# A change to a kernel

A Trainium2 kernel in Tile. Each change is traced through the code before it is run; then its result is given, and at the end why.

## The kernel

This version passes the check below.

~~~python
from contextlib import ExitStack
import numpy as np
import concourse.bass as bass
import concourse.tile as tile
from concourse import mybir
from concourse.masks import make_identity
from concourse._compat import with_exitstack
F32 = mybir.dt.float32
AF = mybir.ActivationFunctionType
ALU = mybir.AluOpType
AX = mybir.AxisListType
P = 128
S = 56
C = 128
WS = 7
SS = 3
SE = S + SS
NH = 4
HD = C // NH
WT = WS * WS
NWR = S // WS
RT = WS * S
NT = S * S
NM = 32
FF = 512
NF = FF // P
TC = 2 * S
NCH = NT // TC
NG = NT // (8 * S)
GT = 8 * S
NL = 4 * S
JP = 64
HB = 512
HALVES = (slice(0, P // 2), slice(P // 2, P))
SQRT_S = float(np.sqrt(float(S)))
QS = HD ** (-0.5)
FF_GROUPS = (HB, HB, HB, HB, HB, 320, 256)
FF_AT = (8, 9, 10, 12, 13, 14, 15)
PW = JP + WT
CONV_BEGIN = NWR + 3
@with_exitstack
def swin_fourier_kernel(
    ctx: ExitStack,
    tc: tile.TileContext,
    x: bass.AP,
    rpb_rev: bass.AP,
    w_qkv_t: bass.AP,
    w_proj_t: bass.AP,
    b_proj: bass.AP,
    w0: bass.AP,
    w1: bass.AP,
    W1: bass.AP,
    b1: bass.AP,
    W2: bass.AP,
    b2: bass.AP,
    shift_mask: bass.AP,
    group_avg: bass.AP,
    dct: bass.AP,
    idct_w: bass.AP,
    idct_h: bass.AP,
    out: bass.AP,
):
    nc = tc.nc
    NB = x.shape[0]
    const = ctx.enter_context(tc.tile_pool(name="const", bufs=1))
    big = ctx.enter_context(tc.tile_pool(name="big", bufs=1))
    work = ctx.enter_context(tc.tile_pool(name="work", bufs=2))
    small = ctx.enter_context(tc.tile_pool(name="small", bufs=2))
    psum = ctx.enter_context(tc.tile_pool(name="psum", bufs=2, space=bass.MemoryType.PSUM))
    dram = ctx.enter_context(tc.tile_pool(name="dram", bufs=2, space=bass.MemoryType.DRAM))
    def bank(tag, bufs):
        return psum.tile([P, HB], F32, tag=tag, name=tag, bufs=bufs)
    def attn_bank():
        return bank("pa", 4)
    def conv_bank():
        return bank("pc", 4)
    def chunks_of(t, b, n0, n1):
        tok = t[b].rearrange("h w c -> (h w) c")
        wrap = (S - SS) // 2
        if n0 < wrap:
            e = min(n1, wrap)
            part = tok[SS * S + n0 * TC : SS * S + e * TC].rearrange("(n p) c -> p n c", p=TC)
            yield n0, e, slice(0, TC), part
        if n0 <= wrap < n1:
            yield wrap, wrap + 1, slice(0, S), t[b, S - 1].unsqueeze(1)
            yield wrap, wrap + 1, slice(S, TC), t[b, 0].unsqueeze(1)
        if n1 > wrap + 1:
            a = max(n0, wrap + 1)
            t0 = (2 * a + SS) % S * S
            part = tok[t0 : t0 + (n1 - a) * TC].rearrange("(n p) c -> p n c", p=TC)
            yield a, n1, slice(0, TC), part
    def halved(dst, lhsT, rhs, start=True, stop=True):
        for p in range(0, dst.shape[0], P // 2):
            ps = slice(p, min(p + P // 2, dst.shape[0]))
            nc.tensor.matmul(dst[ps], lhsT=lhsT[:, ps], rhs=rhs, start=start, stop=stop)
    def load_part(t, b, k):
        h = NCH // 2
        for a, e, p, src in chunks_of(x, b, k * h, (k + 1) * h):
            nc.sync.dma_start(t[p, a:e], src)
    def load_image(b, parts=2):
        t = big.tile([TC, NCH, C], F32, tag="xl", name="xl", bufs=2)
        for k in range(parts):
            load_part(t, b, k)
        return t
    xls = {0: load_image(0)}
    FIRST = ("gavg", "wqkv", "bproj")
    def const_load(shape, src, name):
        t = const.tile(shape, F32, tag=name, name=name)
        (nc.scalar if name in FIRST else nc.sync).dma_start(t, src)
        return t
    ident = const.tile([P, P], F32, tag="ident", name="ident")
    make_identity(nc, ident)
    ident_x = const.tile([TC, 2, SE], F32, tag="ident_x", name="ident_x")
    for r in range(2):
        nc.vector.tensor_copy(ident_x[:, r, :S], ident[:TC, r * S : (r + 1) * S])
        nc.vector.tensor_copy(ident_x[:, r, S:], ident[:TC, r * S : r * S + SS])
    gavg = const_load([P, P], group_avg, "gavg")
    wqkv = const_load([P, 3 * C], w_qkv_t, "wqkv")
    wproj = const_load([P, C], w_proj_t, "wproj")
    bproj = const_load([TC, C], b_proj.partition_broadcast(TC), "bproj")
    rpb = work.tile([P, 4, C], F32, tag="zT", name="rpb").rearrange("p n c -> p (n c)")
    rpb = rpb[:, : NH * WT].rearrange("p (h y x) -> p h y x", h=NH, y=WS)
    nc.vector.memset(rpb, 0.0)
    span = 2 * WS - 1
    with nc.allow_non_contiguous_dma(reason="relative position bias, once"):
        cols = work.tile([P, 4, C], F32, tag="zT", name="rpb_cols").rearrange("p n c -> p (n c)")
        cols = cols[:WS, : NH * span * WS].rearrange("p (h y x) -> p h y x", h=NH, y=span)
        for ix in range(WS):
            src = bass.AP(
                rpb_rev.tensor, rpb_rev.offset + WS - 1 - ix, [[span, NH * span], [1, WS]]
            )
            (nc.scalar if ix % 2 else nc.sync).dma_start(
                cols[ix : ix + 1].rearrange("p h y x -> p (h y) x"), src.unsqueeze(0)
            )
        for iy in range(WS):
            nc.sync.dma_start(
                rpb[iy * WS : (iy + 1) * WS], cols[:, :, WS - 1 - iy : span - iy]
            )
    nc.sync.dma_start(rpb[JP : JP + WT], rpb[0:WT])
    mask_sb = work.tile([P, 4, C], F32, tag="sq", name="mask", bufs=1).rearrange("p n c -> p (n c)")
    mask_sb = mask_sb[:, : 4 * WT].rearrange("p (r k j) -> p r k j", r=2, k=2)
    nc.vector.memset(mask_sb, 0.0)
    for hh in range(2):
        rows = slice(hh * JP, hh * JP + WT)
        for k, src in enumerate((shift_mask[:, 0, 0:WT], shift_mask[:, 2, JP : JP + WT])):
            nc.sync.dma_start(mask_sb[rows, :, k], src.rearrange("r p j -> p r j"))
    NP = NWR // 2
    bm = const.tile([P, 2, 2, NP, 2, WT], F32, tag="bm", name="bm")
    nc.gpsimd.memset(bm, 0.0)
    rpb_f = rpb.rearrange("p (t u) y x -> p t u (y x)", u=2)
    def bias_and_mask(r):
        for t in range(2):
            for half in range(2):
                rows = slice(half * JP, half * JP + WT)
                for k, p0, p1 in ((0, 0, NP - half), (1, NP - half, NP)):
                    for p in range(p0, p1):
                        nc.vector.tensor_tensor(
                            bm[rows, r, t, p],
                            rpb_f[rows, t],
                            mask_sb[rows, r, k].unsqueeze(1).to_broadcast([WT, 2, WT]),
                            ALU.add,
                        )
    bias_and_mask(0)
    dct_w = const_load([TC, 2 * NM], dct, "dct_w")
    dct_h = const.tile([TC, 2 * NM], F32, tag="dct_h", name="dct_h")
    for r in range(0, TC, S):
        nc.sync.dma_start(dct_h[r : r + S - SS], dct[r + SS : r + S])
        nc.sync.dma_start(dct_h[r + S - SS : r + S], dct[r : r + SS])
    idctw = const.tile([P, 2 * S], F32, tag="idctw", name="idctw")
    idcth = const.tile([P, S, 2], F32, tag="idcth", name="idcth")
    with nc.allow_non_contiguous_dma(reason="constant, once"):
        for blk in range(8):
            li = blk // 4
            ls = slice(blk * NM // 2, (blk + 1) * NM // 2)
            modes = slice(blk // 2 * NM + blk % 2, (blk // 2 + 1) * NM, 2)
            nc.sync.dma_start(idctw[ls], idct_w[modes, li * 2 * S : (li + 1) * 2 * S])
            src = idct_h.rearrange("p (h r) -> p h r", r=4)[modes, :, 2 * li : 2 * li + 2]
            nc.sync.dma_start(idcth[ls, : S - SS], src[:, SS:])
            nc.sync.dma_start(idcth[ls, S - SS :], src[:, :SS])
    idcth = idcth.rearrange("p h r -> p (h r)")
    if NB > 1:
        xls[1] = load_image(1)
    w1sb = const_load([P, NM, C], w1, "w1sb")
    w0sb = const_load([P, NM, C], w0, "w0sb")
    wff1 = const_load([P, FF], W1, "wff1")
    b1sb = const_load([P, NF], b1.rearrange("(f p) -> p f", p=P), "b1sb")
    wff2 = const_load([P, NF, C], W2.rearrange("(f p) o -> p f o", p=P), "wff2")
    b2sb = const_load([P, C], b2.partition_broadcast(P), "b2sb")
    mhalf = const.tile([P, 1], F32, tag="mhalf", name="mhalf")
    nc.gpsimd.memset(mhalf, -0.5)
    gmean = const.tile([TC, P], F32, tag="gmean", name="gmean")
    nc.gpsimd.memset(gmean, 1.0 / (4 * NT))
    k_sb = big.tile([P, 2, NWR, WT], F32, tag="k", name="k")
    heads = const.tile([P, 2], F32, tag="heads", name="heads")
    nc.vector.memset(heads, 0.0)
    for h in range(NH):
        nc.vector.memset(heads[h * HD : (h + 1) * HD, h % 2 : h % 2 + 1], 1.0)
    q_sb = big.tile([P, RT + JP - WT], F32, tag="q", name="q")
    nc.gpsimd.memset(q_sb, 0.0)
    v_sb, a_sb = [], []
    for i in range(3):
        v_sb.append(big.tile([P, NWR // 2, C], F32, tag=f"v{i}", name=f"v{i}"))
        a_sb.append(big.tile([P, NH, NP, JP], F32, tag=f"a{i}", name=f"a{i}"))
        nc.gpsimd.memset(a_sb[i], 0.0)
    class Image:
        pass
    def image_begin(b):
        im = Image()
        im.b = b
        im.half = b not in xls
        im.x = load_image(b, 1) if im.half else xls.pop(b)
        im.xw, im.aT = {}, {}
        im.st = small.tile([P, NWR, 6], F32, tag="st0", name="st0", bufs=2)
        im.part = small.tile([TC, 2, C // 4, NWR], F32, tag="part", name="part", bufs=1)
        im.scr = dram.tile([S, S, C], F32, tag="scr", name="scr", bufs=2)
        return im
    def image_groups(im, i):
        pt = [attn_bank(), attn_bank()]
        pts = [
            p[:, : n * S].rearrange("p (j r s) -> p j r s", r=n, s=WS) for p, n in zip(pt, (8, 6))
        ]
        for c in range(7):
            nc.tensor.transpose(
                pts[c // 4][:, :, 2 * (c % 4) : 2 * (c % 4) + 2],
                im.x[:, WS * i // 2 + c],
                ident_x[:, :, SS:].rearrange("p r (j s) -> p j r s", s=WS),
            )
        for k in range(2):
            im.xw[i + k] = big.tile([P, RT + JP - WT], F32, tag="xw", name="xw", bufs=10)
            nc.gpsimd.memset(im.xw[i + k][:, RT:], 0.0)
            xw = im.xw[i + k][:, :RT]
            dst = xw.rearrange("p (j r s) -> p j r s", r=WS, s=WS)
            if k:
                nc.scalar.copy(dst[:, :, 0], pts[0][:, :, WS])
                nc.scalar.copy(
                    dst[:, :, 1:].rearrange("p j r s -> p j (r s)"),
                    pts[1].rearrange("p j r s -> p j (r s)"),
                )
            else:
                nc.scalar.copy(
                    dst.rearrange("p j r s -> p j (r s)"),
                    pts[0][:, :, :WS].rearrange("p j r s -> p j (r s)"),
                )
            nc.vector.bn_stats(im.st[:, i + k], xw)
        if im.b:
            image_bias(im, i)
    def image_bias(im, i):
        n0, n1 = WS * i // 2, WS * (i + 2) // 2
        for a, e in ((n0, n0 + 4), (n0 + 4, n1)):
            piece = im.x[:, a:e]
            nc.gpsimd.tensor_tensor(
                piece, piece, bproj.unsqueeze(1).to_broadcast([TC, e - a, C]), ALU.add
            )
    stat = const.tile([P, C // 4], F32, tag="stat", name="stat")
    nc.vector.memset(stat, 0.0)
    def image_norm(im):
        GR = C // 16
        def average(out, src):
            sums = small.tile([P, GR], F32, tag="gsums", name="gsums", bufs=2)
            nc.vector.tensor_reduce(
                sums, src.rearrange("p (g c) -> p g c", c=4), axis=AX.X, op=ALU.add
            )
            nc.vector.tensor_scalar(
                out.rearrange("p (g c) -> p g c", c=4),
                sums.unsqueeze(2).to_broadcast([P, GR, 4]),
                0.25,
                None,
                ALU.mult,
            )
        yield
        nc.vector.bn_aggr(stat[:, 0:2], im.st)
        turned = small.tile([P, 32], F32, tag="turned", name="turned", bufs=2)
        nc.vector.transpose(turned, stat)
        mean = small.tile([P, 2, 32], F32, tag="gmeans", name="gmeans", bufs=2)
        average(mean[:, 0], turned)
        nc.vector.tensor_tensor(turned, turned, mean[:, 0], ALU.subtract)
        nc.vector.tensor_tensor(turned, turned, turned, ALU.mult)
        average(mean[:, 1], turned)
        back = small.tile([P, 2, 32], F32, tag="back", name="back", bufs=2)
        nc.vector.transpose(
            back.rearrange("p k c -> p (k c)"), mean.rearrange("p k c -> p (k c)")
        )
        gm = back[:, 0, 0:1]
        nc.vector.tensor_scalar(im.xw[0][:, RT : RT + 1], gm, -1.0, None, ALU.mult)
        ve = small.tile([P, 1], F32, tag="ve", name="ve")
        nc.vector.scalar_tensor_tensor(
            out=ve, in0=back[:, 0, 1:2], scalar=1e-5, in1=back[:, 1, 0:1], op0=ALU.add, op1=ALU.add
        )
        rstd = small.tile([P, 1], F32, tag="rstd0", name="rstd0")
        nc.gpsimd.tensor_tensor(rstd, ve, mhalf, ALU.pow)
        im.w = work.tile([P, 3 * C], F32, tag="wn", name="wn")
        yield
        nb = small.tile([P, 1], F32, tag="nb0", name="nb0")
        nc.vector.scalar_tensor_tensor(
            out=nb, in0=gm, scalar=-1.0, in1=rstd, op0=ALU.mult, op1=ALU.mult
        )
        nc.scalar.mul(im.w, wqkv, rstd)
        yield
        pb = attn_bank()
        halved(pb[:, 0:1], wqkv[:, 2 * C :], nb)
        im.bias = small.tile([P, 5], F32, tag="bqkv", name="bqkv")
        nc.vector.tensor_copy(im.bias[:, 2:3], pb[:, 0:1])
        yield
    def attn_qk(im, i, first):
        n = RT if i else RT + 1
        q, src = q_sb, im.xw[i][:, :n]
        pq = attn_bank()
        halved(pq[:, :n], im.w[:, 0:C], src)
        if i == 0:
            nc.scalar.mul(im.bias[:, 0:1], pq[:, RT:n], QS)
        nc.scalar.activation(
            q[:, :RT], pq[:, :RT], AF.Identity, bias=im.bias[:, 0:1], scale=QS
        )
        pk = attn_bank()
        halved(pk[:, :n], im.w[:, C : 2 * C], src)
        if i == 0:
            for u in range(2):
                nc.scalar.mul(im.bias[:, 3 + u : 4 + u], pk[:, RT:n], heads[:, u : u + 1])
        pk3 = pk[:, :RT].rearrange("p (w j) -> p w j", j=WT)
        nc.scalar.activation(
            k_sb[:, 0], pk3, AF.Identity, bias=im.bias[:, 3:4], scale=heads[:, 0:1]
        )
        if first:
            nc.scalar.activation(
                k_sb[:, 1], pk3, AF.Identity, bias=im.bias[:, 4:5], scale=heads[:, 1:2]
            )
        else:
            nc.vector.tensor_scalar(
                k_sb[:, 1], pk3, heads[:, 1:2], im.bias[:, 4:5], ALU.mult, ALU.add
            )
    def attn_v(im, i, r):
        pv = attn_bank()
        for w in (0, 2, 1, 3, 4, 6, 5, 7):
            hs = HALVES[w // 2 % 2]
            j = w // 4 * 2 + w % 2
            nc.tensor.matmul(
                pv[hs, j * C : (j + 1) * C],
                lhsT=im.xw[i][:, w * WT : w * WT + JP],
                rhs=im.w[:, 2 * C : 3 * C],
                start=True,
                stop=True,
            )
        nc.scalar.copy(v_sb[r % 3].rearrange("j p c -> j (p c)"), pv)
    def attn_scores(im, i, r):
        q, a = q_sb, a_sb[r % 3]
        ps = [attn_bank(), attn_bank()]
        for pr in range(NP):
            for hp in range(2):
                cs = HALVES[hp]
                for e in range(2):
                    w = 2 * pr + e
                    nc.tensor.matmul(
                        ps[hp][HALVES[e], pr * 2 * WT : (pr + 1) * 2 * WT],
                        lhsT=q[cs, w * WT : w * WT + JP],
                        rhs=k_sb[cs, :, w],
                        start=True,
                        stop=True,
                    )
        for hp in range(2):
            nc.vector.tensor_tensor(
                a[:, 2 * hp : 2 * hp + 2, :, 0:WT].rearrange("p u w j -> p w u j"),
                ps[hp][:, :RT].rearrange("p (w u j) -> p w u j", u=2, j=WT),
                bm[:, i // (NWR - 1), hp],
                ALU.add,
            )
    def attn_max(r):
        a3 = a_sb[r % 3].rearrange("p t w j -> p (t w) j")[:, :, 0:WT]
        mx = small.tile([P, 2 * NWR], F32, tag="mx", name="mx")
        nc.vector.tensor_reduce(mx, a3, axis=AX.X, op=ALU.max)
        nc.gpsimd.tensor_tensor(
            a3, a3, mx.unsqueeze(2).to_broadcast([P, 2 * NWR, WT]), ALU.subtract
        )
    def attn_exp(r):
        a3 = a_sb[r % 3].rearrange("p t w j -> p (t w) j")[:, :, 0:WT]
        nc.scalar.activation(a3, a3, AF.Exp)
    def attn_divide(r):
        a3 = a_sb[r % 3].rearrange("p t w j -> p (t w) j")[:, :, 0:WT]
        sm = small.tile([P, 2 * NWR], F32, tag="sm", name="sm")
        nc.vector.tensor_reduce(sm, a3, axis=AX.X, op=ALU.add)
        rs = small.tile([P, 2 * NWR], F32, tag="rs", name="rs")
        nc.vector.reciprocal(rs, sm)
        nc.gpsimd.tensor_tensor(
            a3, a3, rs.unsqueeze(2).to_broadcast([P, 2 * NWR, WT]), ALU.mult
        )
    def attn_transpose(im, i, r):
        a = a_sb[r % 3]
        im.aT[i] = []
        for hf in range(2):
            pt = attn_bank()
            for h in range(NH):
                nc.tensor.transpose(
                    pt[:PW, h * P : h * P + PW],
                    a[:PW, h, 2 * hf : 2 * hf + 2].rearrange("p w j -> p (w j)")[:, :PW],
                    ident[:PW, :PW],
                )
            aT = work.tile([P, 4, P], F32, tag="aT", name="aT", bufs=4)
            src = pt[:PW].rearrange("p (m x) -> p m x", x=P)[:, :, :PW]
            if hf:
                nc.scalar.copy(aT[:PW, :, :PW], src)
            else:
                nc.vector.tensor_copy(aT[:PW, :, :PW], src)
            im.aT[i].append(aT)
    def attn_values(im, i, r):
        v = v_sb[r % 3]
        po = [attn_bank(), attn_bank()]
        HALF = RT // 2
        po4 = [p[:, :HALF].rearrange("p (r n s) -> p n r s", r=WS, s=WS) for p in po]
        for f in range(2):
            for e in range(2):
                for h in range(NH):
                    for u in range(2):
                        ks = slice(u * JP, u * JP + WT)
                        nc.tensor.matmul(
                            po4[u][h * HD : (h + 1) * HD, 2 * f + e],
                            lhsT=v[ks, 2 * f + e, h * HD : (h + 1) * HD],
                            rhs=im.aT[i][f][ks, h, e * JP : e * JP + WT],
                            start=True,
                            stop=True,
                        )
        if i % 2 == 0:
            im.oT = work.tile([P, 2 * RT], F32, tag="oT", name="oT")
        oT = im.oT
        oTr = oT[:, i % 2 * RT : (i % 2 + 1) * RT].rearrange("p (r x) -> p r x", x=S)
        for u in range(2):
            src = po[u][:, :HALF].rearrange("p (r f x) -> p r f x", r=WS, f=2)
            x0 = SS + u * 2 * WS
            if not u:
                dst = bass.AP(
                    oTr.tensor, oTr[:, :, x0:].offset, [oTr.ap[0], [S, WS], [4 * WS, 2], [1, 2 * WS]]
                )
                parts = [(dst, src)]
            else:
                n = S - 4 * WS - x0
                parts = [
                    (oTr[:, :, x0 : x0 + 2 * WS], src[:, :, 0]),
                    (oTr[:, :, S - n : S], src[:, :, 1, :n]),
                    (oTr[:, :, 0:SS], src[:, :, 1, n:]),
                ]
            for d, f in parts:
                if u:
                    nc.vector.tensor_scalar(d, f, im.bias[:, 2:3], None, ALU.add)
                else:
                    nc.scalar.activation(d, f, AF.Identity, bias=im.bias[:, 2:3])
    def attn_project(im, i):
        oT = im.oT
        n0, n1 = WS * i // 2, WS * (i + 1) // 2
        base = i // 2 * WS
        pp = attn_bank()
        for n in range(n0, n1):
            halved(
                pp[:TC, (n - n0) * C : (n - n0 + 1) * C],
                oT[:, (n - base) * TC : (n - base + 1) * TC],
                wproj,
            )
        piece = im.x[:, n0:n1]
        nc.vector.tensor_tensor(
            piece,
            pp[:TC, : (n1 - n0) * C].rearrange("p (n c) -> p n c", c=C),
            piece,
            ALU.add,
        )
        nc.sync.dma_start(
            im.scr[2 * n0 : 2 * n1].rearrange("(n r) w c -> (r w) n c", r=2), piece
        )
    def attn_sums(im, i):
        n0, n1 = WS * i // 2, WS * (i + 1) // 2
        piece = im.x[:, n0:n1]
        nc.vector.tensor_reduce(
            im.part[:, 0, :, i],
            piece.rearrange("p n (g c) -> p g n c", c=4),
            axis=AX.XY,
            op=ALU.add,
        )
        yield
        sq = work.tile([P, 4, C], F32, tag="sq", name="sq", bufs=1)[:TC, : n1 - n0]
        nc.scalar.activation(sq, piece, AF.Square)
        nc.vector.tensor_reduce(
            im.part[:, 1, :, i],
            sq.rearrange("p n (g c) -> p g n c", c=4),
            axis=AX.XY,
            op=ALU.add,
        )
        yield
    def fourier_stats(im):
        tot = small.tile([TC, 2, C // 4], F32, tag="tot", name="tot")
        nc.vector.tensor_reduce(
            tot.rearrange("p k g -> p (k g)"),
            im.part.rearrange("p k g i -> p (k g) i")[:, :, : NWR - 1],
            axis=AX.X,
            op=ALU.add,
        )
        yield
        pg = attn_bank()
        rows = (tot, im.part[:, :, :, NWR - 1])
        for k, t in enumerate(rows):
            t = t.rearrange("p k g -> p (k g)")
            halved(pg[:, : C // 2], gmean, t, start=(k == 0), stop=(k == 1))
        own = small.tile([P, 2, C // 4], F32, tag="own", name="own", bufs=1)
        nc.vector.scalar_tensor_tensor(
            out=own,
            in0=pg[:, : C // 2].rearrange("p (k g) -> p k g", k=2),
            scalar=4.0,
            in1=gavg.rearrange("p (g c) -> p g c", c=4)[:, :, 0]
            .unsqueeze(1)
            .to_broadcast([P, 2, C // 4]),
            op0=ALU.mult,
            op1=ALU.mult,
        )
        ms = small.tile([P, 2], F32, tag="ms", name="ms")
        nc.vector.tensor_reduce(ms, own, axis=AX.X, op=ALU.add)
        nm2 = small.tile([P, 1], F32, tag="nm2", name="nm2")
        nc.vector.scalar_tensor_tensor(
            out=nm2, in0=ms[:, 0:1], scalar=-1.0, in1=ms[:, 0:1], op0=ALU.mult, op1=ALU.mult
        )
        ve = small.tile([P, 1], F32, tag="ve1", name="ve1")
        nc.vector.scalar_tensor_tensor(
            out=ve, in0=nm2, scalar=1e-5, in1=ms[:, 1:2], op0=ALU.add, op1=ALU.add
        )
        rstd = small.tile([P, 1], F32, tag="rstd1", name="rstd1")
        nc.gpsimd.tensor_tensor(rstd, ve, mhalf, ALU.pow)
        shift = small.tile([P, 1], F32, tag="shift", name="shift")
        nc.vector.scalar_tensor_tensor(
            out=shift, in0=ms[:, 0:1], scalar=-SQRT_S, in1=rstd, op0=ALU.mult, op1=ALU.mult
        )
        im.rstd, im.shift = rstd, shift
        im.zT, im.zscr = {}, {}
        yield
    CH = 7
    def transform(im, width, g):
        if g == 0:
            y = big.tile([P, NM * S + JP - S], F32, tag="y", name="y", bufs=2)
            nc.gpsimd.memset(y[:, NM * S :], 0.0)
            if width:
                im.yw = y
            else:
                im.yh = y
        y = im.yw if width else im.yh
        if width:
            tok = im.x[:, CH * g : CH * (g + 1)]
        else:
            tok = im.cols.pop(g)
        dct_sb = dct_w if width else dct_h
        py = conv_bank()
        for c in range(CH):
            for hs in HALVES:
                nc.tensor.matmul(
                    py[hs, c * 2 * NM : (c + 1) * 2 * NM],
                    lhsT=tok[:, c, hs],
                    rhs=dct_sb,
                    start=True,
                    stop=True,
                )
        y = y[:, : NM * S].rearrange("p (k s) -> p k s", s=S)
        nc.scalar.mul(
            y[:, :, 2 * CH * g : 2 * CH * (g + 1)].rearrange("p k (n r) -> p k n r", r=2),
            py[:, : 2 * CH * NM].rearrange("p (n k r) -> p k n r", k=NM, r=2),
            im.rstd,
        )
        if g == NCH // CH - 1:
            nc.scalar.activation(y[:, 0], y[:, 0], AF.Identity, bias=im.shift)
    def load_columns(im, g):
        t = work.tile([TC, CH, C], F32, tag="htok", name="htok", bufs=2)
        src = im.scr.rearrange("h (n r) c -> r h n c", r=2)
        for r in range(2):
            nc.sync.dma_start(t[r * S : (r + 1) * S], src[r, :, CH * g : CH * (g + 1)])
        im.cols[g] = t
    def mix(im, width, g):
        y, wmix = (im.yw, w0sb) if width else (im.yh, w1sb)
        if g == 0:
            im.zscr[width] = dram.tile([S, 2, NM // 2, C], F32, tag="zscr", name="zscr", bufs=3)
        pz = conv_bank()
        for c in range(4):
            for u in range(2):
                k = 8 * g + 2 * c + u
                nc.tensor.matmul(
                    pz[u * JP : (u + 1) * JP, c * C : (c + 1) * C],
                    lhsT=y[:, k * S : k * S + JP],
                    rhs=wmix[:, k],
                    start=True,
                    stop=True,
                )
        z = work.tile([P, 4, C], F32, tag="z", name="z", bufs=3)
        nc.scalar.copy(z.rearrange("p k c -> p (k c)"), pz)
        for u in range(2):
            nc.sync.dma_start(
                im.zscr[width][:, u, 4 * g : 4 * g + 4], z[u * JP : u * JP + S]
            )
    LINES = [(l, min(16, S - l)) for l in range(0, S, 16)]
    def load_modes(im, width, g):
        l0, n = LINES[g]
        zT = work.tile([P, 4, C], F32, tag="zT", name="zT", bufs=2)
        nc.sync.dma_start(
            zT[:, : n // 4],
            im.zscr[width][l0 : l0 + n].rearrange("(m r) u k c -> (r u k) m c", r=4),
        )
        im.zT[width, g] = zT
    def modes_back(im, width, g):
        if not width and g == 0:
            im.xf = big.tile([P, S, S], F32, tag="xf", name="xf", bufs=2)
        zT = im.zT.pop((width, g))
        idct = idctw if width else idcth
        l0, n = LINES[g]
        nch = n // 4
        px = [conv_bank(), conv_bank()]
        for c in range(nch):
            for li, ls in enumerate(HALVES):
                for hs in HALVES:
                    nc.tensor.matmul(
                        px[li][hs, c * 2 * S : (c + 1) * 2 * S],
                        lhsT=zT[ls, c, hs],
                        rhs=idct[ls, :],
                        start=True,
                        stop=True,
                    )
        for li in range(2):
            src = px[li][:, : nch * 2 * S]
            if width:
                dst = im.xf[:, l0 : l0 + n].rearrange("p (c l r) w -> p l c (r w)", l=2, r=2)
                nc.vector.tensor_tensor(
                    dst[:, li], src.rearrange("p (c m) -> p c m", c=nch), dst[:, li], ALU.add
                )
            else:
                dst = im.xf[:, :, l0 : l0 + n].rearrange("p h (c l r) -> p l c h r", l=2, r=2)
                nc.scalar.copy(dst[:, li], src.rearrange("p (c h r) -> p c h r", c=nch, r=2))
    def ff_in(im, g):
        t0, n = sum(FF_GROUPS[:g]), FF_GROUPS[g]
        k, last = n // P, n % P
        xff = im.xf.rearrange("p r w -> p (r w)")
        scr_tok = im.scr.rearrange("h w c -> (h w) c")
        res = work.tile([P, 4, C], F32, tag="res", name="res")
        nc.sync.dma_start(
            res[:, :k], scr_tok[t0 : t0 + k * P].rearrange("(n p) c -> p n c", p=P)
        )
        if last:
            nc.sync.dma_start(res[:last, k], scr_tok[t0 + k * P : t0 + n])
        for c0, c1, m in ((0, k, P), (k, k + 1, last)):
            if m:
                nc.gpsimd.tensor_tensor(
                    res[:m, c0:c1],
                    res[:m, c0:c1],
                    b2sb[:m].unsqueeze(1).to_broadcast([m, c1 - c0, C]),
                    ALU.add,
                )
        im.res = res
        im.hid = []
        for f in range(NF):
            ph = conv_bank()
            halved(ph[:, :n], wff1[:, f * P : (f + 1) * P], xff[:, t0 : t0 + n])
            hf = work.tile([P, HB], F32, tag="hid", name="hid", bufs=NF)
            nc.scalar.activation(hf[:, :n], ph[:, :n], AF.Relu, bias=b1sb[:, f : f + 1])
            im.hid.append(hf)
    def ff_out(im, g):
        t0, n = sum(FF_GROUPS[:g]), FF_GROUPS[g]
        k, last = n // P, n % P
        res = im.res
        out_tok = out[im.b].rearrange("h w c -> (h w) c")
        chunks = [P] * k + ([last] if last else [])
        pf = conv_bank()
        for c, m in enumerate(chunks):
            for f in range(NF):
                halved(
                    pf[:m, c * C : (c + 1) * C],
                    im.hid[f][:, c * P : c * P + m],
                    wff2[:, f],
                    start=(f == 0),
                    stop=(f == NF - 1),
                )
        parts = [(0, k, P), (k, k + 1, last)]
        if im.b == NB - 1 and g == len(FF_GROUPS) - 1:
            parts = [(c, c + 1, m) for c, m in enumerate(chunks)]
        for c0, c1, m in parts:
            if m:
                nc.vector.tensor_tensor(
                    res[:m, c0:c1],
                    pf[:m, c0 * C : c1 * C].rearrange("p (n c) -> p n c", c=C),
                    res[:m, c0:c1],
                    ALU.add,
                )
        c = 0
        while c < len(chunks):
            m = chunks[c]
            o = t0 + c * P + SS * S
            if o < NT < o + m:
                nc.sync.dma_start(out_tok[o:NT], res[: NT - o, c])
                nc.sync.dma_start(out_tok[: o + m - NT], res[NT - o : m, c])
                c += 1
                continue
            e = c + 1
            while len(parts) == 2 and e < len(chunks) and chunks[e] == m and (o >= NT or o + (e + 1 - c) * m <= NT):
                e += 1
            o %= NT
            nc.sync.dma_start(
                out_tok[o : o + (e - c) * m].rearrange("(n p) c -> p n c", p=m), res[:m, c:e]
            )
            c = e
    images = {}
    def row(r):
        return (images[r // NWR], r % NWR) if 0 <= r < NB * NWR else (None, 0)
    def fourier(cycle):
        b, c = divmod(cycle - CONV_BEGIN, NWR)
        return [(images[b - k], c + k * NWR) for k in (1, 0) if 0 <= b - k < NB]
    def back_groups(c):
        if c in (5, 6, 7, 8):
            return [(c >= 7, (c + 1) % 2 * 2 + j) for j in range(2)]
        return []
    def load_back(cycle):
        for im, c in fourier(cycle):
            for width, g in back_groups(c):
                load_modes(im, width, g)
    def nothing():
        while True:
            yield
    def load_first(cycle):
        for im, c in fourier(cycle):
            if c == 0:
                load_columns(im, 0)
                load_columns(im, 1)
    def halves_first(cycle, norm):
        for im, c in fourier(cycle):
            if c == 0:
                im.stats = fourier_stats(im)
                im.cols = {}
                next(im.stats)
        last, j = row(cycle - 4)
        sums = attn_sums(last, j) if last and cycle > CONV_BEGIN else nothing()
        next(sums)
        im, i = row(cycle)
        if im:
            attn_qk(im, i, False)
        next(norm)
        next(sums)
        for im, c in fourier(cycle):
            if c in FF_AT:
                ff_in(im, FF_AT.index(c))
        for im, c in fourier(cycle):
            if c == 0:
                next(im.stats)
    def has_ff(cycle):
        return any(c in FF_AT for _, c in fourier(cycle))
    def half_columns(cycle, rest=False):
        for im, c in fourier(cycle):
            if rest and c != 3:
                continue
            if c == 0:
                for g in range(4):
                    transform(im, True, g)
            elif c in (1, 2):
                for g in (2 * c - 2, 2 * c - 1):
                    transform(im, False, g)
                    if c == 1:
                        load_columns(im, g + 2)
            elif c == 3:
                for g in range(2):
                    mix(im, False, g + 2 * rest)
            elif c in (4, 5):
                for g in (2 * c - 8, 2 * c - 7):
                    mix(im, True, g)
    def quarters(cycle):
        im, i = row(cycle)
        if im:
            attn_scores(im, i, cycle)
        for im, c in fourier(cycle):
            for width, g in back_groups(c):
                modes_back(im, width, g)
    def eighths(cycle):
        im, i = row(cycle - 3)
        if im:
            attn_values(im, i, cycle - 3)
    def full(cycle):
        for k in (2, 1) if cycle % 2 == 0 else ():
            im, i = row(cycle - k)
            if im:
                attn_transpose(im, i, cycle - k)
            if k == 2 and row(cycle)[0]:
                attn_max(cycle)
        next_groups(cycle)
    def next_groups(cycle):
        b, i = divmod(cycle, NWR)
        if b + 1 < NB:
            for j in {(4 if b == 0 else 5): (0, 2), (5 if b == 0 else 6): (4, 6)}.get(i, ()):
                image_groups(images[b + 1], j)
    def last_out(cycle):
        for im, c in fourier(cycle):
            if c in FF_AT:
                ff_out(im, FF_AT.index(c))
    def halves_last(cycle, norm):
        im, i = row(cycle)
        if im:
            attn_v(im, i, cycle)
        if has_ff(cycle):
            half_columns(cycle)
        half_columns(cycle, True)
        load_back(cycle + 1)
        next_begin(cycle)
        load_first(cycle)
        next(norm)
        if row(cycle)[0]:
            attn_exp(cycle)
            attn_divide(cycle)
        im, j = row(cycle - 3)
        if im:
            last_out(cycle)
            attn_project(im, j)
        next(norm)
    def next_begin(cycle):
        b, i = divmod(cycle, NWR)
        if b + 1 < NB and i == 3:
            images[b + 1] = image_begin(b + 1)
        if b + 1 < NB and i == 4 and images[b + 1].half:
            load_part(images[b + 1].x, b + 1, 1)
    def first_rows(cycle, norm):
        im, i = row(cycle)
        if im:
            attn_qk(im, i, True)
        if cycle:
            attn_exp(cycle - 1)
        im3, i3 = row(cycle - 3)
        if im3:
            attn_values(im3, i3, cycle - 3)
        im2, i2 = row(cycle - 2)
        if im2:
            attn_transpose(im2, i2, cycle - 2)
        if cycle:
            attn_divide(cycle - 1)
        if im:
            attn_scores(im, i, cycle)
            attn_max(cycle)
        if im3:
            attn_project(im3, i3)
        next(norm)
        last, j = row(cycle - 4)
        if last:
            for _ in attn_sums(last, j):
                pass
        if im:
            attn_v(im, i, cycle)
        if cycle < NWR // 2:
            image_bias(im, 2 * cycle)
        if cycle == 1:
            bias_and_mask(1)
        next(norm)
        next_begin(cycle)
        next_groups(cycle)
        if cycle == CONV_BEGIN - 1:
            attn_exp(cycle)
            attn_divide(cycle)
            for _ in attn_sums(im3, i3):
                pass
            last, j = row(cycle - 1)
            attn_transpose(last, j, cycle - 1)
        next(norm)
    ET = mybir.EngineType
    with tc.manual_schedule(engines={ET.PE, ET.Activation, ET.DVE, ET.Pool, ET.SP}):
        images[0] = image_begin(0)
        for i in range(0, NWR, 2):
            image_groups(images[0], i)
        for _ in image_norm(images[0]):
            pass
        norm = nothing()
        for cycle in range(NB * NWR + CONV_BEGIN + FF_AT[-1] - NWR + 1):
            if cycle < CONV_BEGIN:
                first_rows(cycle, norm)
            else:
                halves_first(cycle, norm)
                if not row(cycle - 3)[0]:
                    half_columns(cycle)
                    half_columns(cycle, True)
                    load_first(cycle)
                    last_out(cycle)
                    quarters(cycle)
                    load_back(cycle + 1)
                    continue
                if not has_ff(cycle):
                    half_columns(cycle)
                eighths(cycle)
                quarters(cycle)
                if row(cycle)[0] and cycle % 2:
                    attn_max(cycle)
                full(cycle)
                halves_last(cycle, norm)
            b, i = divmod(cycle, NWR)
            norm = nothing()
            if i == (NWR - 2 if b else NWR - 3) and b + 1 < NB:
                norm = image_norm(images[b + 1])
                next(norm)
def _constants():
    inner, edge = np.zeros(WS, np.int64), (np.arange(WS) >= WS - SS).astype(np.int64)
    mask = np.zeros((2, 3, P, WT), np.float32)
    for r, rows in enumerate((inner, edge)):
        for s in range(3):
            for half in range(2):
                cols = edge if (s == 2 and half == 1) else inner
                region = (2 * rows[:, None] + cols[None, :]).reshape(-1)
                m = np.where(region[:, None] != region[None, :], -100.0, 0.0)
                mask[r, s, half * JP : half * JP + WT] = m
    gavg = np.kron(np.eye(C // 4), np.full((4, 4), 0.25)).astype(np.float32)
    n = np.arange(S)
    d = np.cos(np.pi * (n[None, :] + 0.5) * np.arange(NM)[:, None] / S) * np.sqrt(2.0 / S)
    d[0] = np.sqrt(1.0 / S)
    two, four = np.eye(2), np.eye(4)
    dct = np.einsum("rq,kw->rwkq", two, d).reshape(TC, 2 * NM)
    idct_w = np.einsum("rq,kw->rkqw", four, d).reshape(4 * NM, NL)
    idct_h = np.einsum("rq,kh->rkhq", four, d).reshape(4 * NM, NL)
    out = {"shift_mask": mask, "group_avg": gavg, "dct": dct}
    out |= {"idct_w": idct_w, "idct_h": idct_h}
    return {k: np.ascontiguousarray(v, dtype=np.float32) for k, v in out.items()}
def kernel(**inputs):
    import concourse.bacc as _bacc
    from concourse.bass_utils import run_bass_kernel_spmd as _run
    x = np.asarray(inputs["x"])
    given = {
        "x": x,
        "rpb_rev": np.asarray(inputs["L0_conv_rpb_table"])[::-1].T,
        "w_qkv_t": np.asarray(inputs["L0_conv_w_qkv"]).T,
        "w_proj_t": np.asarray(inputs["L0_conv_w_proj"]).T,
        "b_proj": inputs["L0_conv_b_proj"],
        "w0": np.asarray(inputs["L1_conv_w0"]).transpose(0, 2, 1),
        "w1": np.asarray(inputs["L1_conv_w1"]).transpose(0, 2, 1),
        "W1": inputs["L1_conv_W1"],
        "b1": inputs["L1_conv_b1"],
        "W2": inputs["L1_conv_W2"],
        "b2": inputs["L1_conv_b2"],
    }
    given |= _constants()
    nc = _bacc.Bacc("TRN2", target_bir_lowering=False, num_devices=1)
    arrays, args = {}, []
    for name, a in given.items():
        a = np.ascontiguousarray(a)
        arrays[f"in_{name}_dram"] = a
        args.append(
            nc.dram_tensor(
                f"in_{name}_dram", a.shape, mybir.dt.from_np(a.dtype), kind="ExternalInput"
            ).ap()
        )
    args.append(nc.dram_tensor("out_0_dram", x.shape, F32, kind="ExternalOutput").ap())
    with tile.TileContext(nc) as tc:
        swin_fourier_kernel(tc, *args)
    r = _run(nc, [arrays], core_ids=[0])
    return r.results[0]["out_0_dram"]
~~~

## The check

Each version is built for the chip and then run in the instruction-level simulator with its race detector on. The run must end, and the outputs must be finite and agree with the reference within bounds. A version can fail by a data race, a semaphore race, a deadlock, NaN or inf, wrong values, a read of memory that it has not written, or a refusal by the build. The simulator fills memory that was never written with NaN and refuses most reads of bytes that still belong to an earlier tile. Tile gives a tile its slot at its first write; tiles of one tag take their slots in the order in which the code first writes them, while other ready work may be reordered; a deadlock over slots is found when the kernel is built. The race detector takes semaphore waits and drains, with what follows from them, as order. Queue order serves between TensorE's matmuls and transposes, except in the row-tile case below; on another engine it does not order a compute instruction's write after an earlier compute instruction's read, whatever the distance. It also counts as data races, when nothing orders them, two engines on one PSUM bank and 32-partition quadrant, reads included; two matmuls from different row tiles of one tiling mode into one bank and quadrant; and two Pool instructions in which different Q7 cores both read or both write the same 16 partitions, the cores being counted from each operand's start partition. A wait on an engine's compute instruction covers its earlier compute instructions. Most reads of SBUF or PSUM bytes last written under another tensor's name are refused, padding included.

## Change 1, to the kernel above

~~~diff
--- before.py
+++ after.py
@@ -148,19 +148,19 @@
     bm = const.tile([P, 2, 2, NP, 2, WT], F32, tag="bm", name="bm")
     nc.gpsimd.memset(bm, 0.0)
     rpb_f = rpb.rearrange("p (t u) y x -> p t u (y x)", u=2)
-    def bias_and_mask(r):
-        for t in range(2):
-            for half in range(2):
-                rows = slice(half * JP, half * JP + WT)
-                for k, p0, p1 in ((0, 0, NP - half), (1, NP - half, NP)):
-                    for p in range(p0, p1):
-                        nc.vector.tensor_tensor(
-                            bm[rows, r, t, p],
-                            rpb_f[rows, t],
-                            mask_sb[rows, r, k].unsqueeze(1).to_broadcast([WT, 2, WT]),
-                            ALU.add,
-                        )
-    bias_and_mask(0)
+    def bias_and_mask(r, part):
+        t, half = divmod(part, 2)
+        rows = slice(half * JP, half * JP + WT)
+        for k, p0, p1 in ((0, 0, NP - half), (1, NP - half, NP)):
+            for p in range(p0, p1):
+                nc.vector.tensor_tensor(
+                    bm[rows, r, t, p],
+                    rpb_f[rows, t],
+                    mask_sb[rows, r, k].unsqueeze(1).to_broadcast([WT, 2, WT]),
+                    ALU.add,
+                )
+    for part in range(4):
+        bias_and_mask(0, part)
     dct_w = const_load([TC, 2 * NM], dct, "dct_w")
     dct_h = const.tile([TC, 2 * NM], F32, tag="dct_h", name="dct_h")
     for r in range(0, TC, S):
@@ -215,7 +215,7 @@
         im.scr = dram.tile([S, S, C], F32, tag="scr", name="scr", bufs=2)
         return im
     def image_groups(im, i):
-        pt = [attn_bank(), attn_bank()]
+        pt = [conv_bank() if i % 4 else attn_bank() for _ in range(2)]
         pts = [
             p[:, : n * S].rearrange("p (j r s) -> p j r s", r=n, s=WS) for p, n in zip(pt, (8, 6))
         ]
@@ -289,6 +289,7 @@
         rstd = small.tile([P, 1], F32, tag="rstd0", name="rstd0")
         nc.gpsimd.tensor_tensor(rstd, ve, mhalf, ALU.pow)
         im.w = work.tile([P, 3 * C], F32, tag="wn", name="wn")
+        im.bias = small.tile([P, 5], F32, tag="bqkv", name="bqkv")
         yield
         nb = small.tile([P, 1], F32, tag="nb0", name="nb0")
         nc.vector.scalar_tensor_tensor(
@@ -298,7 +299,6 @@
         yield
         pb = attn_bank()
         halved(pb[:, 0:1], wqkv[:, 2 * C :], nb)
-        im.bias = small.tile([P, 5], F32, tag="bqkv", name="bqkv")
         nc.vector.tensor_copy(im.bias[:, 2:3], pb[:, 0:1])
         yield
     def attn_qk(im, i, first):
@@ -622,10 +622,9 @@
             else:
                 dst = im.xf[:, :, l0 : l0 + n].rearrange("p h (c l r) -> p l c h r", l=2, r=2)
                 nc.scalar.copy(dst[:, li], src.rearrange("p (c h r) -> p c h r", c=nch, r=2))
-    def ff_in(im, g):
+    def load_residual(im, g):
         t0, n = sum(FF_GROUPS[:g]), FF_GROUPS[g]
         k, last = n // P, n % P
-        xff = im.xf.rearrange("p r w -> p (r w)")
         scr_tok = im.scr.rearrange("h w c -> (h w) c")
         res = work.tile([P, 4, C], F32, tag="res", name="res")
         nc.sync.dma_start(
@@ -633,6 +632,22 @@
         )
         if last:
             nc.sync.dma_start(res[:last, k], scr_tok[t0 + k * P : t0 + n])
+        im.next_res = res
+    def ff_in(im, g):
+        t0, n = sum(FF_GROUPS[:g]), FF_GROUPS[g]
+        xff = im.xf.rearrange("p r w -> p (r w)")
+        im.res = im.next_res
+        im.hid = []
+        for f in range(NF):
+            ph = conv_bank()
+            halved(ph[:, :n], wff1[:, f * P : (f + 1) * P], xff[:, t0 : t0 + n])
+            hf = work.tile([P, HB], F32, tag="hid", name="hid", bufs=NF)
+            nc.scalar.activation(hf[:, :n], ph[:, :n], AF.Relu, bias=b1sb[:, f : f + 1])
+            im.hid.append(hf)
+    def ff_residual(im, g):
+        n = FF_GROUPS[g]
+        k, last = n // P, n % P
+        res = im.res
         for c0, c1, m in ((0, k, P), (k, k + 1, last)):
             if m:
                 nc.gpsimd.tensor_tensor(
@@ -641,14 +656,6 @@
                     b2sb[:m].unsqueeze(1).to_broadcast([m, c1 - c0, C]),
                     ALU.add,
                 )
-        im.res = res
-        im.hid = []
-        for f in range(NF):
-            ph = conv_bank()
-            halved(ph[:, :n], wff1[:, f * P : (f + 1) * P], xff[:, t0 : t0 + n])
-            hf = work.tile([P, HB], F32, tag="hid", name="hid", bufs=NF)
-            nc.scalar.activation(hf[:, :n], ph[:, :n], AF.Relu, bias=b1sb[:, f : f + 1])
-            im.hid.append(hf)
     def ff_out(im, g):
         t0, n = sum(FF_GROUPS[:g]), FF_GROUPS[g]
         k, last = n // P, n % P
@@ -707,6 +714,8 @@
         for im, c in fourier(cycle):
             for width, g in back_groups(c):
                 load_modes(im, width, g)
+            if c in FF_AT:
+                load_residual(im, FF_AT.index(c))
     def nothing():
         while True:
             yield
@@ -727,7 +736,7 @@
         im, i = row(cycle)
         if im:
             attn_qk(im, i, False)
-        next(norm)
+        next(norm, None)
         next(sums)
         for im, c in fourier(cycle):
             if c in FF_AT:
@@ -735,6 +744,9 @@
         for im, c in fourier(cycle):
             if c == 0:
                 next(im.stats)
+        for im, c in fourier(cycle):
+            if c in FF_AT:
+                ff_residual(im, FF_AT.index(c))
     def has_ff(cycle):
         return any(c in FF_AT for _, c in fourier(cycle))
     def half_columns(cycle, rest=False):
@@ -766,18 +778,18 @@
         im, i = row(cycle - 3)
         if im:
             attn_values(im, i, cycle - 3)
-    def full(cycle):
+    def full(cycle, early):
         for k in (2, 1) if cycle % 2 == 0 else ():
             im, i = row(cycle - k)
             if im:
                 attn_transpose(im, i, cycle - k)
-            if k == 2 and row(cycle)[0]:
+            if k == 2 and row(cycle)[0] and not early:
                 attn_max(cycle)
         next_groups(cycle)
     def next_groups(cycle):
         b, i = divmod(cycle, NWR)
         if b + 1 < NB:
-            for j in {(4 if b == 0 else 5): (0, 2), (5 if b == 0 else 6): (4, 6)}.get(i, ()):
+            for j in ({4: (0, 2), 5: (4, 6)} if b == 0 else {6: (0, 2, 4, 6)}).get(i, ()):
                 image_groups(images[b + 1], j)
     def last_out(cycle):
         for im, c in fourier(cycle):
@@ -793,7 +805,7 @@
         load_back(cycle + 1)
         next_begin(cycle)
         load_first(cycle)
-        next(norm)
+        next(norm, None)
         if row(cycle)[0]:
             attn_exp(cycle)
             attn_divide(cycle)
@@ -801,7 +813,7 @@
         if im:
             last_out(cycle)
             attn_project(im, j)
-        next(norm)
+        next(norm, None)
     def next_begin(cycle):
         b, i = divmod(cycle, NWR)
         if b + 1 < NB and i == 3:
@@ -827,7 +839,7 @@
             attn_max(cycle)
         if im3:
             attn_project(im3, i3)
-        next(norm)
+        next(norm, None)
         last, j = row(cycle - 4)
         if last:
             for _ in attn_sums(last, j):
@@ -836,27 +848,27 @@
             attn_v(im, i, cycle)
         if cycle < NWR // 2:
             image_bias(im, 2 * cycle)
-        if cycle == 1:
-            bias_and_mask(1)
-        next(norm)
+        for part in {1: (0,), 2: (1,), 3: (2, 3)}.get(cycle, ()):
+            bias_and_mask(1, part)
+        if cycle == NWR - 1:
+            next(norm, None)
         next_begin(cycle)
         next_groups(cycle)
         if cycle == CONV_BEGIN - 1:
+            for _ in attn_sums(im3, i3):
+                pass
             attn_exp(cycle)
             attn_divide(cycle)
-            for _ in attn_sums(im3, i3):
-                pass
             last, j = row(cycle - 1)
             attn_transpose(last, j, cycle - 1)
-        next(norm)
     ET = mybir.EngineType
     with tc.manual_schedule(engines={ET.PE, ET.Activation, ET.DVE, ET.Pool, ET.SP}):
         images[0] = image_begin(0)
         for i in range(0, NWR, 2):
             image_groups(images[0], i)
-        for _ in image_norm(images[0]):
-            pass
-        norm = nothing()
+        norm = image_norm(images[0])
+        for _ in range(3):
+            next(norm)
         for cycle in range(NB * NWR + CONV_BEGIN + FF_AT[-1] - NWR + 1):
             if cycle < CONV_BEGIN:
                 first_rows(cycle, norm)
@@ -872,17 +884,20 @@
                     continue
                 if not has_ff(cycle):
                     half_columns(cycle)
+                early = cycle < 2 * NWR + 3 and cycle % 2 == 0
+                if early:
+                    full(cycle, early)
                 eighths(cycle)
                 quarters(cycle)
-                if row(cycle)[0] and cycle % 2:
+                if row(cycle)[0] and (cycle % 2 or early):
                     attn_max(cycle)
-                full(cycle)
+                if not early:
+                    full(cycle, early)
                 halves_last(cycle, norm)
             b, i = divmod(cycle, NWR)
-            norm = nothing()
             if i == (NWR - 2 if b else NWR - 3) and b + 1 < NB:
                 norm = image_norm(images[b + 1])
-                next(norm)
+                next(norm, None)
 def _constants():
     inner, edge = np.zeros(WS, np.int64), (np.arange(WS) >= WS - SS).astype(np.int64)
     mask = np.zeros((2, 3, P, WT), np.float32)
~~~

### Trace

1. Hunks in order.
- `bias_and_mask` takes a `part`; writes `bm[rows, r, t, p]`.
- `image_groups`: `pt` comes from tag "pc" when `i % 4` is nonzero, else "pa".
- `im.bias` tile() call moves ahead of the second yield; tag "bqkv".
- `ff_in` splits into `load_residual` (DMA, tag "res", bufs 2), `ff_in` and `ff_residual` (Pool add of `b2sb`).
- `load_back` calls `load_residual`; `halves_first` calls `ff_residual`.
- `next(norm)` becomes `next(norm, None)`; two calls in `first_rows` are reduced to one at cycle 7.
- `full(cycle, early)` moves ahead of `eighths` on early even cycles; tag "aT", `a_sb`.
- `next_groups`: for b ≥ 1, all four groups at i = 6; tag "xw", bufs 10.
- `bias_and_mask(1, part)` at cycles 1 to 3, reading `rpb` (tag "zT") and `mask_sb` (tag "sq", bufs 1).
- Cycle 10: `attn_sums` goes before `attn_exp`.
- `norm` persists across cycles; image 0 gets three steps up front.

2. Constants: NWR = 8, CONV_BEGIN = 11. NB comes from `x.shape[0]` and is not printed. `image_norm` has four segments: N1 is empty, N2 makes the statistics and writes `xw[0][:, RT]`, N3 writes `nb` and `im.w`, and N4 writes `bias[:, 2:3]`.

3. Image 0. Three steps run N1 to N3, so `im.w` is written and `im.bias` exists before `attn_qk` at cycle 0. That call writes columns 0, 3 and 4 before reading them. N4 runs at the `next(norm, None)` of cycle 0. Column 2 is first read in `attn_values` at cycle 3, after its write.

4. Image 1. N1 runs at the end of cycle 5, after groups 4 and 6 in that cycle. N2 runs in cycle 6, N3 at the first call of cycle 7, and N4 at `if cycle == NWR - 1`. `attn_qk` for row 8 finds everything written. "wn" and "bqkv" have two slots; image 0's tiles are last read at cycles 7 and 10.

5. Image 2. Groups 0, 2, 4 and 6 run in `full(14)`; the second half of its `x` is loaded at cycle 12. N1 follows at the end of cycle 14. Cycle 15 has three calls, giving N2, N3 and N4 before row 16. The calls in between meet an exhausted generator and return None.

6. Does "xw" run out of slots at cycle 14? There, `early` is true (14 < 19), so `full` runs after `attn_qk` of row 6 but before `attn_v` of row 6 in `halves_last`. Image 1's `xw[6]` and `xw[7]` are live, and eight new tiles make 10, equal to `bufs=10`. Tiles 0 to 5 were last read by `attn_v` at cycles 8 to 13, issued earlier. At cycle 22 the count is again 2 + 8. It fits exactly.

7. PSUM tags. In `image_groups`, each "pc" or "pa" pair is written by transposes and drained by `nc.scalar.copy` within the call. `modes_back`, `ff_in` and `ff_out` also finish their banks within their calls, so no bank is held across another allocation.

8. Does "sq" deadlock on `mask_sb`? The last read of `mask_sb` is parts 2 and 3 at cycle 3. The first `sq` write is in `attn_sums` for `row(cycle - 4)`, at cycle 4, after those reads on every queue. The first "zT" load is at the end of cycle 15. `bm[:, 1]` is first read for i = 7 (`i // (NWR - 1)`), at cycle 7, and parts 0 to 3 cover every (t, half) by cycle 3.

9. "aT" with bufs 4; each row takes two tiles. In `first_rows(10)`, values of row 7 run, then the transpose of row 8, and at the end row 9: four live tiles. Cycle 11 is odd: values of row 8 free two, and `full` transposes nothing. Entering cycle 12, only row 9's two tiles are live.

10. Cycle 12 in the passing order: `eighths` runs `attn_values` of row 9, freeing everything, and `full` then transposes rows 10 and 11 into four slots.

11. Cycle 12 in the new order: `early = cycle < 2 * NWR + 3 and cycle % 2 == 0` is true, so `full(12, True)` comes first. `for k in (2, 1)` transposes row 10, whose two tiles fill the four slots with row 9's. Row 11 then needs two more: six live against `bufs=4`. Their writes wait for the release of row 9's tiles, whose readers are the matmuls in `attn_values` of row 9, issued later in `eighths(12)`.

12. Is that a cycle, given that the waiting copies are on VectorE and ScalarE and the readers on TensorE? Under `tc.manual_schedule` the streams follow the code order.
- TensorE: transposes of row 10 (banks A, B), row 11 (C, D), then `attn_values` into `po` (two more "pa" tiles).
- `next_groups(12)` has i = 4, b = 1, and adds nothing between them.
- `bank("pa", 4)` has four slots, so `po[0]` and `po[1]` reuse A and B once the copies of row 10 finish. Those copies have free "aT" slots and complete.
- The matmuls of row 9 can therefore run without the blocked copies.

13. Is the release of row 9's tiles otherwise tied to the blocked queues? The readers of `im.aT[i][f]` are only those matmuls. Their operands are `v_sb[0]`, written at cycle 9, and aT tiles written at cycle 10. A manual order alone forms no cycle if `po` takes A and B. But Tile assigns slots while it walks the schedule. The copy `nc.vector.tensor_copy(aT[:PW, :, :PW], src)` for row 11 is reached with no free slot, and the release that it needs stands later in the program. With per-engine order kept and cross-engine order free, TensorE proceeds, releases the tiles and the copies follow. The evacuations of `po` sit behind those copies and nothing earlier waits on them. If the manual schedule is one total order, the build finds a deadlock here. Cycles 14, 16 and 18 repeat the pattern; at 14, `image_groups` takes "pa" banks in between.

14. Cycle 14 in detail, where row 11's aT tiles are live.
- A and B take row 12, and C and D take row 13, whose copies block on both VectorE and ScalarE.
- `image_groups(images[2], 0)` gets A and B. Its `nc.scalar.copy` into `xw` is behind the blocked `nc.scalar.copy(aT...)` on ScalarE, a strict FIFO, so A and B stay held.
- j = 2 takes two "pc" banks. j = 4 needs two "pa" banks, and all four are held.
- TensorE stops at those transposes, ahead of `attn_values` of row 11, which alone releases the aT slots.
The cycle closes on any schedule that keeps per-engine order, provided NB ≥ 3 (`b + 1 < NB`). The `half` load path and the `xls` lookup are written for such batches.

15. "res". In `halves_last` the load for the next cycle's group sits in `load_back(cycle + 1)`, before `last_out` of this cycle's: at most two live tiles in two slots. The first, c = 8, reads `scr` long after its stores. `ff_residual` precedes `ff_out` in each cycle. Moving `attn_sums` at cycle 10 keeps it after `attn_project`.

16. Weighing. The norm stepping, "sq", "xw" and "res" close. The "aT" overcommit on early cycles is a possible slot deadlock at cycle 12 and a certain one at cycle 14 when NB ≥ 3. The forecast is a deadlock found at build.

Verdict before the run: it deadlocks (chance of passing: 6 in 100).

### Result

The version deadlocked.

~~~text
DeadlockException: Deadlock detected!
Tile aT_2105 (needed by I-2106, InstTensorCopy from kernel.py::401) is waiting for a slot of tag 'aT' (without tag= or offset=, a tile's tag is its name) of pool 'work' (bufs=4); all of that tag's slots are held by aT_1812, aT_1819, aT_2091, aT_2098.
Tile pa_2154 (needed by I-2156, InstMatmult from kernel.py::223) is waiting for a slot of tag 'pa' (without tag= or offset=, a tile's tag is its name) of pool 'psum' (bufs=4); all of that tag's slots are held by pa_2100, pa_2107, pa_2114, pa_2115.
If the tiles on a line above must be live at the same time, raise bufs= for their tag or give some of them another tag.
  line 951, in kernel: with tile.TileContext(nc) as tc:
~~~

## Trying a fix

Step 14 found it: aT_1812 and aT_1819 are row 11's, aT_2091 and aT_2098 row 12's; aT_2105 is row 13's. pa_2154 is group j = 4's bank, stuck ahead of `attn_values`. Moving `next_groups` behind that call supplies the release; six "aT" slots would need 4 KiB more.

~~~diff
--- before.py
+++ after.py
@@ -786,5 +786,4 @@
             if k == 2 and row(cycle)[0] and not early:
                 attn_max(cycle)
-        next_groups(cycle)
     def next_groups(cycle):
         b, i = divmod(cycle, NWR)
@@ -894,4 +893,5 @@
                 if not early:
                     full(cycle, early)
+                next_groups(cycle)
                 halves_last(cycle, norm)
             b, i = divmod(cycle, NWR)
~~~

At cycle 14 `attn_values` now follows the transposes directly, takes the banks that row 12's copies free, and releases row 11's tiles for row 13's copies. Cycle 12 already got through the build in that order. "xw" still needs exactly 2 + 8 of 10 slots, and no space is added. The remaining risk is a fault in the norm stepping or the residual loads that the deadlock hid; it looks small. Chance of passing: 88 in 100.

The patched version passed the check.

The run confirms that `attn_values` ahead of `next_groups` ends the circular wait; the patched version was not run on a chip. This cures the fault: the early transposes stay. Only at cycle 14 does the patch give something up, the early issue of image 2's groups before the values and scores. `eighths(cycle)` between the two transposes of `full` would be another place, not tried here. The hunks were not tested one by one.

## Why change 1 failed

The message gives the slot rule: a tile waits while all slots of its tag are held. Within an engine the order is the code's, under `tc.manual_schedule`; on the chip too, by the Trainium skill's "PSUM — Partial Sum Buffer", ScalarE is strict FIFO and matmuls keep program order. Before the change, `eighths(cycle)` stood ahead of `full(cycle)`, so the older row's readers were issued first and the two new rows fitted the four "aT" slots. After it, at cycle 14, the transposes of group j = 4 stand ahead of `attn_values` of row 11 on TensorE and wait for a "pa" bank. Row 13 holds two of the four, and its copies wait for an "aT" slot; group j = 0 holds the other two, and its copies stand behind row 13's on ScalarE. Only `attn_values` of row 11 frees an "aT" slot.

On a chip. The build stops while the instructions are being ordered, so no program exists and nothing reaches a chip.

The trace in hindsight. Step 14 decided it, and the message matches it.

Step 7's "no bank is held across another allocation" is false: four "pa" banks were still held when the next was requested, as step 14 itself later showed.

Step 14 rested on NB ≥ 3, a shape not printed, and the message confirms it. Step 13's doubt is settled: the build got past cycle 12, where six "aT" tiles were wanted against four slots, so that overcommit alone was no deadlock. The patched version keeps that overcommit at the early cycles and passes. It also keeps all four groups at i = 6, which bears out step 6's "xw" count.

To carry over. When a producer is moved ahead of the call that reads the previous tiles of its tag, count live tiles against `bufs` at that point. If the count is over, check whether the releasing reader, or anything ahead of it on its engine, needs a slot or a result that waits for the blocked writes or for work queued behind them.
